# A change to a kernel

A Trainium2 kernel in raw Bass. Each change is traced through the code before it is run; then its result is given, and at the end why.

## The inputs

From the reference program:

~~~python
kernel_name = 'mk_vit_tower_postln_d1_tok_img1024_r4_a9d4b1'
~~~

The reference program's inputs, by name, type and shape:

~~~text
x: float32 [64, 3, 96, 96]
L0_tok_g1: float32 [768]
L0_tok_b1: float32 [768]
L0_tok_W_mlp: float32 [768, 256]
L0_tok_b_mlp: float32 [256]
L0_tok_g2: float32 [256]
L0_tok_b2: float32 [256]
L0_attn_w_qkv: float32 [256, 768]
L0_attn_w_o: float32 [256, 256]
L0_attn_log_xi: float32 [16]
L0_ffn_gate_w: float32 [64, 256]
L0_ffn_gate_bias: float32 [64]
L0_ffn_eg_w: float32 [64, 128, 256]
L0_ffn_eu_w: float32 [64, 128, 256]
L0_ffn_ed_w: float32 [64, 256, 128]
L0_ffn_sg_w: float32 [256, 256]
L0_ffn_su_w: float32 [256, 256]
L0_ffn_sd_w: float32 [256, 256]
~~~

## The kernel

This version passes the check below. Parts that the changes do not touch are left out, as marked.

~~~python
from contextlib import ExitStack
import concourse.bass as bass
from concourse import mybir
F32 = mybir.dt.float32
U32 = mybir.dt.uint32
I32 = mybir.dt.int32
ALU = mybir.AluOpType
ACT = mybir.ActivationFunctionType
AX = mybir.AxisListType
ENG = mybir.EngineType
P = 128
IMAGES, SEQ = 64, 36
TOK = IMAGES * SEQ
TILES = TOK // P
PATCH = 768
PC = PATCH // P
D = 256
DC = D // P
HEADS, DH = 16, 16
HALF = HEADS // 2
CI = 8
CHUNKS = IMAGES // CI
CT = CI * SEQ
PAIRS = CI // 2
QP = 64 + SEQ
TRI = 3
GROUPS = -(-HEADS // TRI)
SETUP = PAIRS
VW = DH + 1
EXPERTS, INTER = 64, 128
NGROUP, TOPG, TOPK = 8, 4, 6
SHARED = 256
TOK_EPS = -1e-05
LN_EPS = 1e-05
MASKED = -1e30
# ... lines 36 to 42 stand in the diff
E_TILES = -(-((TOK * TOPK + EXPERTS * (P - 1)) // P) // SUMS) * SUMS
W_SLOTS = 8
T_OFF, T_EXPERT, T_SLOT, T_LOAD, T_COLS = 0, 1, 2, 3, 4
CONST_AT = {}
_n = 0
for _name, _w in (("ident", P), ("k_heads", HALF), ("v_heads", HEADS), ("cos", SEQ), ("sin", SEQ),
                  ("causal", SEQ), ("dist", SEQ), ("decays", HEADS), ("experts", EXPERTS), ("groups", NGROUP),
                  ("before", P), ("ones", P), ("region", EXPERTS), ("tile", 2), ("pad_row", ROW)):
    CONST_AT[_name] = (_n, _w)
    _n += _w
CONST_W = _n
SHARED_W = 2 * HALF * CT + CI * D + CI * HEADS * VW + 4 * CT
HEAD_ORDER = [h for h in range(HEADS) if h >> 1 & 1] + [h for h in range(HEADS) if not h >> 1 & 1]
def wait(eng, sem, value):
    if isinstance(value, int) and value <= 0:
        return
    eng.wait_ge(sem, value)
# ... lines 60 to 68 left out
def walk(eng, tiles, steps, slots=2, peel=0, begin=None):
    lag = max(l for _, l in steps)
    head = max(peel, slots * -(-(slots + lag) // slots))
    loops = (tiles - head) // slots
    def at(s, base, first, last):
        for step, l in steps:
            slot = (s - l) % slots
            visit = base + (s - l - slot) // slots
            if first and visit < 0 or last and visit * slots + slot >= tiles:
                continue
            step(visit * slots + slot, visit, slot)
    for s in range(head):
        at(s, 0, True, False)
    with eng.Fori(head // slots, head // slots + loops) as visit:
        if begin:
            begin(visit)
        for s in range(slots):
            at(s, visit, False, False)
    for s in range(head + slots * loops, tiles + lag):
        at(s, 0, False, True)
def program(nc, patches, w_tok, rows, b1_col, g1_col, w_q, w_k, w_qs, w_ks, w_v, w_o, gate_w, log_xi,
# ... lines 90 to 96 left out
    with ExitStack() as ctx:
        def sb(name, shape, dt=F32):
            return ctx.enter_context(nc.sbuf_tensor(name, shape, dt))
        def sem(name):
            return ctx.enter_context(nc.semaphore(name))
        banks = [ctx.enter_context(nc.psum_tensor(f"bank{i}", [P, 512], F32)) for i in range(8)]
        cst = sb("cst", [P, CONST_W])
        k_of = {n: cst[:, a:a + w] for n, (a, w) in CONST_AT.items()}
        ident = k_of["ident"]
        wt = sb("wt", [P, PC, D])
        wtg = sb("wtg", [P, PC, D])
        g1s = sb("g1s", [P, PC])
        b1s = sb("b1s", [P, PC])
        brow = sb("brow", [P, 3 * D + EXPERTS])
        tok_bias = sb("tok_bias", [P, D])
        g2b, b2b = brow[:, D:2 * D], brow[:, 2 * D:3 * D]
        gate_b = brow[:, 3 * D:]
        wq, wk, wqs, wks = sb("wq", [P, DC, D]), sb("wk", [P, DC, D]), sb("wqs", [P, DC, P]), sb("wks", [P, DC, P])
        wv, wo = sb("wv", [P, DC, D]), sb("wo", [P, DC, D])
        gw = sb("gw", [P, DC, EXPERTS])
        wsh = sb("wsh", [P, DC, 2 * SHARED])
# ... lines 118 to 120 left out
        minus_half = sb("minus_half", [P, 1])
        hT = sb("hT", [P, DC, TOK])
        big = ctx.enter_context(ExitStack())
        names = ("steps_settled pool_settled pe_settled sp_settled consts_in weights_in tok_w_in small_in late_in "
                 "half_set wtg_ready bias_mm tok_bias_ready xi_exp xi_rec bias_set "
                 "x_stats x_var x_rstd x_normed x_turned xT_out tok_mm "
                 "h_sum h_stats h_var h_rstd h_normed h_scaled h_ready h_turned hT_out v_mm v_out "
                 "qk_mm k_mul q_mul k_rot q_rot kexp_out q_out v_masked p_zero "
                 "scores_mm biased maxed shifted exped p_turned pT_act pT_dve pv_mm sum_inv attended "
                 "a_turned aT_out wo_mm r_sum r_stats r_var r_rstd h2_ready h2_turned h2T_out "
                 "gate_mm gate_sig score route_steps "
                 "top_inv h2_copied chosen ranked place "
                 "rows_ready counted counts_start zeros_set ids_made kept_h2 "
                 "tab slots_set table_set table_out table_in ends_out pads_out pads_out_pool sums_zeroed "
                 "sh_up_mm sh_silu sh_act sh_down_mm sh_added "
                 "x_turned_e xT_out_e meta up_mm silu act_ready act_turned actT_out down_mm y_ready "
                 "f_pairs f_first f_pool f_sum f_stats f_var f_rstd f_ready").split()
        S = {n: sem(n) for n in names}
        x_in, h_stored, v_stored = ([sem(f"{n}{u}") for u in range(A_SLOTS)] for n in ("x_in", "h_stored", "v_stored"))
        vrep_in, a_stored = [sem(f"vrep_in{r}") for r in range(PAIRS)], [sem(f"a_stored{u}") for u in range(2)]
        a_in, h_in = ([sem(f"{n}{u}") for u in range(2)] for n in ("a_in", "h_in"))
# ... lines 142 to 156 stand in the diff
        def carve(start, shape, letters):
            size = 1
            for n in shape:
                size *= n
            flat = shared[:, start:start + size]
# ... lines 162 to 171 stand in the diff
        vbd, _n = carve(_n, [PAIRS, 2, HEADS, VW], "r i h w")
        tmp, _n = carve(_n, [4, CT], "n t")
        assert _n <= SHARED_W
        sc = sb("sc", [P, 2, HEADS, SEQ])
        mx = sb("mx", [P, 2, HEADS])
        pr = sb("pr", [P, 2, HEADS * SEQ])
        pT = sb("pT", [P, 2, GROUPS, P])
        si = sb("si", [P, 2, HEADS])
        ao = sb("ao", [P, 2, D])
        ai = sb("ai", [P, 2, D])
        hi = sb("hi", [P, 2, D])
        aT = sb("aT", [P, 2, DC, P])
        h2Ts = sb("h2Ts", [P, 2, DC, P])
        h2 = sb("h2", [P, 2, D])
        dsp = sb("dsp", [P, 2, TOPK, ROW])
# ... lines 187 to 200 left out
        ids = sb("ids", [P, TILES], U32)
        zeros = sb("zeros", [P, D])
        acc = sb("acc", [P, TILES, D])
        kexp = [kexp0, acc[:, :, :].rearrange("p t d -> p (t d)")[:, 0:2 * HALF * CT].rearrange("p (a h t) -> p a h t", a=2, h=HALF)]
        sha, _n = carve(W_SLOTS * 3 * D, [SHARED // P, 2, 3 * P], "m a n")
# ... lines 206 to 212 left out
        moe, _n = carve(0, [W_SLOTS, 3 * D], "w n")
        xe = sb("xe", [P, SUMS, ROW])
        xeT = sb("xeT", [P, 2, DC, P])
        meta = sb("meta", [P, SUMS, 2])
        ids2 = sb("ids2", [P, SUMS], U32)
        sg = sb("sg", [P, 2, INTER])
        ae = sb("ae", [P, 2, INTER])
        aeT = sb("aeT", [P, 2, P])
        ye = sb("ye", [P, SUMS, D])
        si4, _n = carve(0, [E_SLOTS, SUMS, D], "u k d")
        assert _n <= SHARED_W
        of, _n = carve(_n, [E_SLOTS, D], "u d")
        block = ctx.enter_context(nc.Block())
        def rows_of(dram, t):
            return dram[bass.ds(t * P, P), :] if not isinstance(t, int) else dram[t * P:(t + 1) * P, :]
        def part_of(dram, t, rows):
            return dram[bass.ds(t * rows, rows), :] if not isinstance(t, int) else dram[t * rows:(t + 1) * rows, :]
        def cols_of(ap, t):
            return ap[:, :, bass.ds(t * P, P)] if not isinstance(t, int) else ap[:, :, t * P:(t + 1) * P]
# ... lines 232 to 238 stand in the diff
            with eng.Fori(first // 4, past // 4) as e:
                _, some_ends = nc.values_load_multi_w_load_instructions(
                    ends[0:1, bass.ds(4 * e, 4)], engines=(engine,), min_val=0, max_val=SPARE - P,
                    skip_runtime_bounds_check_because="an expert has at most TOK rows in its region of TOK + P")
                for end in some_ends:
                    eng.dma_start(sent[bass.ds(end, P), :], k_of["pad_row"]).then_inc(S[signal], 16)
        def table_row(n):
            return table[0:1, n * T_COLS:(n + 1) * T_COLS] if isinstance(n, int) else table[0:1, bass.ds(n * T_COLS, T_COLS)]
        BLOCKS = TILES // 3
        @block.sync
        def _(sp):
            sp.dma_start(cst[:, :], consts).then_inc(S["consts_in"], 16)
            sp.dma_start(g1s[:, :], g1_col).then_inc(S["tok_w_in"], 16)
            sp.dma_start(b1s[:, :], b1_col).then_inc(S["tok_w_in"], 16)
            sp.dma_start(wt[:, :, :], w_tok).then_inc(S["tok_w_in"], 16)
            sp.dma_start(brow[:, :], rows.to_broadcast([P, 3 * D + EXPERTS])).then_inc(S["small_in"], 16)
            sp.dma_start(xi[:, :], log_xi.to_broadcast([P, HEADS])).then_inc(S["small_in"], 16)
            def load_x(t, n, u):
                wait(sp, S["x_turned"], t - A_SLOTS + 1)
                sp.dma_start(xs[:, u, :], rows_of(patches, t)).then_inc(x_in[u], 16)
# ... lines 259 to 274 stand in the diff
                for c in range(TRI):
                    sp.dma_start(vrep[c * SEQ:(c + 1) * SEQ, u % PAIRS, :, :],
                                 part_of(v_dram, t, 2 * SEQ).rearrange("(i k) d -> k i d", k=SEQ)).then_inc(vrep_in[u % PAIRS], 16)
            def zero_sums(t, n, u):
                rows = SUMS * (TOK + P) // (IMAGES // 2)
                sp.dma_start(part_of(sums, t, rows).rearrange("(t p) d -> p t d", t=4),
                             zeros[0:rows // 4, :].rearrange("p (a d) -> p a d", a=1).to_broadcast([rows // 4, 4, D])).then_inc(S["sums_zeroed"], 16)
            def store_a(t, n, u):
                sp.wait_ge(S["attended"], t + 1)
                for i in range(2):
                    sp.dma_start(part_of(a_dram, 2 * t + i, SEQ), ao[64 * i:64 * i + SEQ, u % 2, :]).then_inc(a_stored[u % 2], 16)
            walk_pairs(sp, [(load_v, 0), (zero_sums, 0), (store_a, SETUP + 2)])
            for u in range(2):
                sp.wait_ge(a_stored[u], 16 * 2 * CHUNKS * PAIRS // 2)
            def load_c(t, n, u):
# ... lines 290 to 293 left out
            walk(sp, TILES, [(load_c, 0)])
            sp.wait_ge(S["ends_out"], 1)
            for u in range(2):
                sp.wait_ge(rows_sent[u], 16 * TOPK * (TILES // 2))
# ... lines 298 to 315 left out
            walk(sp, E_TILES, [(load_e, 0)], SUMS, peel=W_SLOTS)
            for k in range(SUMS):
                sp.wait_ge(y_added[k], 16 * (E_TILES // SUMS))
            def load_sums(t, n, u):
                wait(sp, S["f_sum"], t - E_SLOTS + 1)
                each = sums.rearrange("(k n) d -> n k d", k=SUMS)
                rows = each[bass.ds(t * P, P), :, :] if not isinstance(t, int) else each[t * P:(t + 1) * P, :, :]
                sp.dma_start(si4[:, u, :, :], rows).then_inc(sums_in[u], 16)
            walk(sp, TILES, [(load_sums, 0)], E_SLOTS)
            for u in range(E_SLOTS):
                sp.wait_ge(o_stored[u], 16 * in_slot(u))
        @block.gpsimd
        def _(pool):
            pool.memset(minus_half[:, :], -0.5).then_inc(S["half_set"], 1)
            pool.memset(pr[:, :, :], 0.0).then_inc(S["p_zero"], 1)
            pool.memset(zeros[:, :], 0.0).then_inc(S["zeros_set"], 1)
# ... lines 332 to 341 stand in the diff
                pool.wait_ge(S["h_normed"], t + 1)
# ... lines 343 to 352 stand in the diff
            pool.tensor_copy(vbd[0:TRI * SEQ, :, :, :, DH].rearrange("p r i h -> p (r i) h"),
                             v_mask.rearrange("p (a h) -> p a h", a=1).to_broadcast([TRI * SEQ, CI, HEADS]))
            def mask_v(t, n, u):
                r = u % PAIRS
                pool.wait_ge(vrep_in[r], 16 * TRI * (2 * n + u // PAIRS + 1))
                wait(pool, S["pv_mm"], t - PAIRS + 1)
                for i in range(2):
                    last = pool.tensor_tensor(
                        vbd[0:TRI * SEQ, r, i, :, 0:DH], vrep[0:TRI * SEQ, r, i, :].rearrange("p (h d) -> p h d", h=HEADS),
                        v_mask.rearrange("p (h a) -> p h a", a=1).to_broadcast([TRI * SEQ, HEADS, DH]), ALU.mult)
                last.then_inc(S["v_masked"], 1)
            def shift(t, n, u):
                pool.wait_ge(S["maxed"], t + 1)
                pool.tensor_tensor(sc[0:QP, u % 2, :, :], sc[0:QP, u % 2, :, :],
                                   mx[0:QP, u % 2, :].rearrange("p (h a) -> p h a", a=1).to_broadcast([QP, HEADS, SEQ]),
                                   ALU.subtract).then_inc(S["shifted"], 1)
# ... lines 369 to 376 left out
            walk(pool, TILES, [(power("r_var", "r_rstd", ve, rs), 1), (send, 5)])
            pool.wait_ge(S["ends_out"], 1)
            for u in range(2):
                pool.wait_ge(rows_sent[u], 16 * TOPK * (TILES // 2))
# ... lines 381 to 390 left out
            def add_y(n, v, u):
                pool.wait_ge(S["y_ready"], n + 1)
                wait(pool, y_added[u], 16 * v)
                settled(pool, S["pool_settled"])
                pool.indirect_dma_start(sums, bass.IndirectOffsetOnAxis(ap=ids2[:, u:u + 1], axis=0),
                                        ye[:, u, :], None, compute_op=ALU.add).then_inc(y_added[u], 16)
            pool.wait_ge(S["sums_zeroed"], 16 * (IMAGES // 2))
            walk(pool, E_TILES, [(meta_out, 1), (add_y, 4)], SUMS)
            def f_pool(t, n, u):
                pool.wait_ge(sums_in[u], 16 * (n + 1))
                pool.tensor_tensor(si4[:, u, 2, :], si4[:, u, 2, :], si4[:, u, 3, :], ALU.add).then_inc(S["f_pool"], 1)
            walk(pool, TILES, [(f_pool, 0), (power("f_var", "f_rstd", ve, rs), 1)], E_SLOTS)
        @block.scalar
        def _(act):
            act.wait_ge(S["small_in"], 32)
# ... lines 406 to 428 stand in the diff
                c, k_out = 2 * n + u // PAIRS, kexp[u // PAIRS]
                if u % PAIRS == 1:
                    act.wait_ge(S["k_rot"], c + 1)
                    wait(act, S["scores_mm"], (c - 1) * PAIRS)
                    for h in range(HALF):
                        last = act.activation(k_out[:, 0, h, :], krot[:, :], ACT.Copy, scale=k_of["k_heads"][:, h:h + 1])
                    last.then_inc(S["kexp_out"], 1)
                if u % PAIRS == 3:
                    act.wait_ge(S["qk_mm"], 3 * c + 3)
                    for h in range(HALF):
                        act.activation(k_out[:, 1, h, :], banks[7][:, 0:CT], ACT.Copy, scale=k_of["k_heads"][:, h:h + 1])
                    act.activation(qT[:, u // PAIRS, 1, :], banks[6][:, 0:CT], ACT.Copy).then_inc(S["q_out"], 1)
            def exps(t, n, u):
                act.wait_ge(S["shifted"], t + 1)
                wait(act, S["p_turned"], t - 1)
                act.activation(pr[0:QP, u % 2, :], sc[0:QP, u % 2, :, :], ACT.Exp).then_inc(S["exped"], 1)
            def pT_out(t, n, u):
                act.wait_ge(S["p_turned"], t + 1)
                wait(act, S["pv_mm"], t - 1)
                act.activation(pT[0:TRI * SEQ, u % 2, 0:4, 0:QP], banks[2][0:TRI * SEQ, 0:4 * QP].rearrange("p (g q) -> p g q", g=4),
                               ACT.Copy).then_inc(S["pT_act"], 1)
            walk_pairs(act, [(spread_k, 0), (pT_out, SETUP + 1), (exps, SETUP)])
            def aT_out(t, n, u):
                act.wait_ge(S["a_turned"], t + 1)
                wait(act, S["wo_mm"], t - 1)
                act.activation(aT[:, u, :, :], banks[0][:, 0:D], ACT.Copy).then_inc(S["aT_out"], 1)
            def h2T_out(t, n, u):
                act.wait_ge(S["h2_turned"], t + 1)
                wait(act, S["gate_mm"], t - 1)
                turned = banks[2][:, 0:D].rearrange("p (c k) -> p c k", c=DC)
                act.activation(h2Ts[:, u, :, :], turned, ACT.Copy)
                act.activation(cols_of(hT, t), turned, ACT.Copy).then_inc(S["h2T_out"], 1)
# ... lines 461 to 464 left out
            def keep_h2(t, n, u):
                act.wait_ge(S["h2_ready"], t + 1)
                act.activation(at(acc, t), h2[:, u, :], ACT.Copy).then_inc(S["kept_h2"], 1)
            def copy_h2(t, n, u):
                act.wait_ge(S["kept_h2"], t + 1)
                wait(act, rows_sent[u], 16 * TOPK * n)
                row = acc[:, bass.ds(t, 1), :] if not isinstance(t, int) else acc[:, t:t + 1, :]
                act.activation(dsp[:, u, :, 0:D], row.to_broadcast([P, TOPK, D]), ACT.Copy).then_inc(S["h2_copied"], 1)
            walk(act, TILES, [(h2T_out, 2), (aT_out, 0), (keep_h2, 2), (gate_out, 2), (copy_h2, 4)])
# ... lines 474 to 479 left out
            def xeT_out(n, v, u):
                act.wait_ge(S["x_turned_e"], n + 1)
                wait(act, S["up_mm"], n - 1)
                act.activation(xeT[:, u % 2, :, :], banks[u % 2][:, 0:D], ACT.Copy).then_inc(S["xT_out_e"], 1)
# ... lines 484 to 487 left out
            def aeT_out(n, v, u):
                act.wait_ge(S["act_turned"], n + 1)
                wait(act, S["down_mm"], n - 1)
                act.activation(aeT[:, u % 2, :], banks[4 + u % 2][:, 0:P], ACT.Copy).then_inc(S["actT_out"], 1)
            walk(act, E_TILES, [(silu, 2), (aeT_out, 3), (xeT_out, 0)], SUMS)
# ... lines 493 to 495 left out
            walk(act, TILES, [(store_o, 0)], E_SLOTS)
        @block.vector
        def _(dve):
            dve.wait_ge(S["tok_w_in"], 48)
            for c in range(PC):
                last = dve.tensor_scalar(wtg[:, c, :], wt[:, c, :], g1s[:, c:c + 1], None, ALU.mult)
            last.then_inc(S["wtg_ready"], 1)
            dve.wait_ge(S["small_in"], 32)
            dve.wait_ge(S["bias_mm"], 1)
            dve.tensor_tensor(tok_bias[:, :], banks[7][:, 0:D], brow[:, 0:D], ALU.add).then_inc(S["tok_bias_ready"], 1)
            dve.wait_ge(S["tok_bias_ready"], 1)
            dve.wait_ge(S["xi_exp"], 1)
            dve.wait_ge(S["consts_in"], 16)
            dve.reciprocal(xi[:, :], xi[:, :]).then_inc(S["xi_rec"], 1)
            dve.wait_ge(S["xi_rec"], 1)
            dve.tensor_tensor(xi[:, :], xi[:, :], k_of["decays"], ALU.mult).then_inc(S["xi_rec"], 1)
            dve.wait_ge(S["xi_rec"], 2)
            for h in range(HEADS):
# ... lines 514 to 553 stand in the diff
                return ap.rearrange("p (i k) -> p i k", i=CI)
            def rotate(t, n, u):
                c = 2 * n + u // PAIRS
                if u % PAIRS > 1:
                    return
                table = ("cos", "sin")
                mul, done, out = (("k_mul", "k_rot", krot[:, :]), ("q_mul", "q_rot", qT[:, u // PAIRS, 0, :]))[u % PAIRS]
                part = tmp[:, 2 * (u % PAIRS):2 * (u % PAIRS) + 2, :]
                dve.wait_ge(S["qk_mm"], 3 * c + 1 + u % PAIRS)
                wait(dve, S[done], c)
                for k in range(2):
                    dve.tensor_tensor(images(part[:, k, :]), images(banks[6 + k][:, 0:CT]), per_image(k_of[table[k]]), ALU.mult).then_inc(S[mul], 1)
                dve.wait_ge(S[mul], 2 * c + 2)
                if u % PAIRS == 0:
                    wait(dve, S["kexp_out"], c)
                else:
                    wait(dve, S["scores_mm"], (c - 1) * PAIRS)
                dve.tensor_tensor(out, part[:, 0, :], part[:, 1, :], ALU.add).then_inc(S[done], 1)
            def soft(t, n, u):
                dve.wait_ge(S["scores_mm"], t + 1)
                wait(dve, S["exped"], t - 1)
                for half in range(2):
                    last = dve.scalar_tensor_tensor(
# ... lines 577 to 579 left out
                        op0=ALU.mult, op1=ALU.add)
# ... lines 581 to 588 left out
            def divide(t, n, u):
# ... lines 590 to 594 left out
                dve.tensor_tensor(ao[0:QP, u % 2, :].rearrange("p (h d) -> p h d", h=HEADS), o[:, :, 0:DH],
                                  si[0:QP, u % 2, :].rearrange("p (h a) -> p h a", a=1).to_broadcast([QP, HEADS, DH]),
                                  ALU.mult).then_inc(S["attended"], 1)
            walk_pairs(dve, [(soft, SETUP), (rotate, 0), (pT_out, SETUP + 1), (divide, SETUP + 2)])
            def r_sum(t, n, u):
                dve.wait_ge(S["wo_mm"], t + 1)
                dve.wait_ge(h_in[u], 16 * (n + 1))
                dve.tensor_tensor(hl[:, u, :], banks[1][:, 0:D], hi[:, u, :], ALU.add).then_inc(S["r_sum"], 1)
            r_bn, r_aggr, r_eps = norm_steps(lambda u: [hl[:, u, :]], st2, mv2, ve, LN_EPS, "r_stats", "r_var")
# ... lines 604 to 606 left out
            def r_norm(t, n, u):
# ... lines 608 to 610 left out
                dve.tensor_scalar(h2[:, u, :], hl[:, u, :], mv2[:, u, 0:1], rs[:, u, :], ALU.subtract, ALU.mult).then_inc(S["h2_ready"], 1)
# ... lines 612 to 618 left out
            def add_bias(t, n, u):
                dve.wait_ge(S["gate_sig"], t + 1)
                dve.tensor_tensor(rt[:, u, 1, :], rt[:, u, 0, :], gate_b, ALU.add).then_inc(S["score"], 1)
# ... lines 622 to 636 left out
            def group_mask(t, n, u):
                after(4, t)
                dve.tensor_reduce(gm[:, u, 0, :], geq[:, u, :, :].rearrange("p j g -> p g j"), AX.X, ALU.add).then_inc(S["route_steps"], 1)
            def mask_scores(t, n, u):
                after(5, t)
                dve.tensor_tensor(by_group(rt[:, u, 2, :]), by_group(rt[:, u, 1, :]), beside(gm[:, u, 0, :], 2, [NGROUP, EXPERTS // NGROUP]),
                                  ALU.mult).then_inc(S["route_steps"], 1)
# ... lines 644 to 651 left out
            def top_sum(t, n, u):
                after(7, t)
                dve.tensor_reduce(tsum[:, u, 0:1], t8[:, u, 0:TOPK], AX.X, ALU.add).then_inc(S["route_steps"], 1)
# ... lines 655 to 658 left out
            def top_eps(t, n, u):
                after(9, t)
                dve.tensor_scalar(tsum[:, u, 1:2], tsum[:, u, 0:1], 1e-8, None, ALU.add).then_inc(S["top_inv"], 1)
            def choose(t, n, u):
                after(10, t)
                wait(dve, S["ranked"], t - 1)
                dve.tensor_reduce(chosen[:, u, :], teq[:, u, :, :].rearrange("p j g -> p g j"), AX.X, ALU.add).then_inc(S["chosen"], 1)
# ... lines 666 to 668 left out
            def count(t, n, u):
                dve.wait_ge(S["ranked"], t + 1)
                dve.tensor_tensor(place[:, u, :], banks[4 + u][:, 0:EXPERTS], counts[:, u, :], ALU.add).then_inc(S["place"], 1)
                dve.tensor_tensor(counts[:, 1 - u, :], banks[4 + u][:, EXPERTS:2 * EXPERTS], counts[:, u, :], ALU.add).then_inc(S["counted"], 1)
            def place_all(t, n, u):
                dve.wait_ge(S["place"], 4 * t + 1)
                dve.wait_ge(S["counted"], t + 1)
                dve.tensor_tensor(place[:, u, :], place[:, u, :], k_of["region"], ALU.add).then_inc(S["place"], 1)
            def place_chosen(t, n, u):
                dve.wait_ge(S["place"], 4 * t + 2)
                dve.tensor_tensor(tpl[:, u, :, :], teq[:, u, :, :], beside(place[:, u, :], 1, [TOPK, EXPERTS]), ALU.mult).then_inc(S["place"], 1)
            def place_sum(t, n, u):
                dve.wait_ge(S["place"], 4 * t + 3)
                dve.tensor_reduce(dest[:, u, :], tpl[:, u, :, :], AX.X, ALU.add).then_inc(S["place"], 1)
            def finish_rows(t, n, u):
# ... lines 684 to 686 left out
                i = ids[:, t:t + 1] if isinstance(t, int) else ids[:, bass.ds(t, 1)]
                dve.tensor_copy(dsp[:, u, :, D + 1].bitcast(U32), i.to_broadcast([P, TOPK]))
                dve.tensor_scalar(dsp[:, u, :, D], t8[:, u, 0:TOPK], tsum[:, u, 0:1], None, ALU.mult)
# ... lines 690 to 692 left out
            walk(dve, TILES, [(r_sum, 1), (add_bias, 3), (r_start, 1), (group_max, 3), (r_aggr, 1), (group_top, 3), (r_eps, 1),
# ... lines 694 to 696 left out
            def shared_out(b):
                for m in range(SHARED // P):
# ... lines 699 to 701 left out
                    dve.tensor_tensor(sha[:, m, 1, :], sha[:, m, 0, :], banks[2 * m + 1][:, 0:3 * P], ALU.mult).then_inc(S["sh_act"], 1)
                dve.wait_ge(S["sh_down_mm"], b + 1)
                for c in range(3):
                    tile = 3 * b + c
                    last = dve.tensor_tensor(acc[:, tile, :], banks[4 + 2 * (b % 2) + c // 2][:, (c % 2) * D:(c % 2 + 1) * D], acc[:, tile, :], ALU.add)
# ... lines 707 to 714 left out
            then(dve.tensor_tensor(begin, cnt, k_of["region"], ALU.add))
            then(dve.tensor_copy(ends[:, :], begin[0:1, :]))
            dve.sem_inc(S["ends_out"], 1)
            dve.wait_ge(S["kept_h2"], TILES)
            then(dve.tensor_scalar(tiles, cnt, float(P - 1), None, ALU.add))
# ... lines 720 to 723 left out
            then(dve.tensor_tensor_scan(until, tiles, tiles, 0.0, ALU.add, ALU.bypass))
            then(dve.tensor_tensor(start, until, tiles, ALU.subtract))
            for b in range(2):
# ... lines 727 to 730 left out
                then(dve.tensor_reduce(v[0], part[0], AX.X, ALU.add))
                then(dve.tensor_tensor(part[1], part[0], tiles, ALU.mult))
                then(dve.tensor_reduce(v[1], part[1], AX.X, ALU.add))
                then(dve.scalar_tensor_tensor(out=part[2], in0=start, scalar=n, in1=some, op0=ALU.is_le, op1=ALU.mult))
                then(dve.tensor_reduce(v[2], part[2], AX.X, ALU.add))
                then(dve.scalar_tensor_tensor(out=part[3], in0=start, scalar=n, in1=some, op0=ALU.is_equal, op1=ALU.mult))
                then(dve.tensor_reduce(v[3], part[3], AX.X, ALU.add))
                then(dve.tensor_tensor(v[4], n, v[1], ALU.subtract))
                then(dve.tensor_scalar(v[4], v[4], float(P), None, ALU.mult))
                then(dve.tensor_scalar(v[5], v[0], float(CAP), None, ALU.mult))
                then(dve.tensor_tensor(v[4], v[4], v[5], ALU.add))
# ... lines 742 to 753 left out
            def act_out(n, v, u):
                dve.wait_ge(S["silu"], n + 1)
                wait(dve, S["act_turned"], n - 1)
                dve.tensor_tensor(ae[:, u % 2, :], sg[:, u % 2, :], banks[2 + u % 2][:, INTER:2 * INTER], ALU.mult).then_inc(S["act_ready"], 1)
            def y_out(n, v, u):
# ... lines 759 to 761 left out
                dve.tensor_scalar(ids2[:, u:u + 1], meta[:, u, 1:2].bitcast(U32), u * (TOK + P), None, ALU.add)
                dve.tensor_scalar(ye[:, u, :], banks[6 + u % 2][:, 0:D], meta[:, u, 0:1], None, ALU.mult).then_inc(S["y_ready"], 1)
            walk(dve, E_TILES, [(act_out, 2), (y_out, 4)], SUMS)
            dve.wait_ge(S["sh_added"], BLOCKS)
            def f_pairs(t, n, u):
                dve.wait_ge(sums_in[u], 16 * (n + 1))
                dve.tensor_tensor(si4[:, u, 0, :], si4[:, u, 0, :], si4[:, u, 1, :], ALU.add).then_inc(S["f_pairs"], 1)
            def f_first(t, n, u):
                dve.wait_ge(S["f_pairs"], t + 1)
                dve.tensor_tensor(hl[:, u % 2, :], at(acc, t), si4[:, u, 0, :], ALU.add).then_inc(S["f_first"], 1)
            def f_sum(t, n, u):
                dve.wait_ge(S["f_first"], t + 1)
                dve.wait_ge(S["f_pool"], t + 1)
                dve.tensor_tensor(hl[:, u % 2, :], hl[:, u % 2, :], si4[:, u, 2, :], ALU.add).then_inc(S["f_sum"], 1)
            f_bn, f_aggr, f_eps = norm_steps(lambda u: [hl[:, u % 2, :]], st2, mv2, ve, LN_EPS, "f_stats", "f_var")
            def f_start(t, n, u):
                dve.wait_ge(S["f_sum"], t + 1)
                f_bn(t, n, u)
            def f_norm(t, n, u):
# ... lines 781 to 787 stand in the diff
            for c in range(PC):
                last = pe.matmul(banks[7][:, 0:D], b1s[:, c:c + 1].to_broadcast([P, P]), wt[:, c, :], start=(c == 0), stop=(c == PC - 1))
            last.then_inc(S["bias_mm"], 1)
            pe.wait_ge(S["wtg_ready"], 1)
            pe.wait_ge(S["consts_in"], 16)
            def turn_x(t, n, u):
                pe.wait_ge(S["x_normed"], t + 1)
                wait(pe, S["xT_out"], t)
                for c in range(PC):
                    last = pe.transpose(banks[c // 3][:, (c % 3) * P:(c % 3 + 1) * P], xs[:, u, c * P:(c + 1) * P], ident)
# ... lines 798 to 823 stand in the diff
            pe.wait_ge(S["xT_out"], TILES)
            def project_qk(t, n, u):
                c, r = 2 * n + u // PAIRS, u % PAIRS
                if r == 3:
                    return
                if r == 0:
                    wait(pe, S["q_out"], c)
                else:
                    pe.wait_ge(S[("k_mul", "q_mul")[r - 1]], 2 * c + 2)
                for b, w, half in (((6, wk, 0), (7, wks, 0)), ((6, wq, 0), (7, wqs, 0)), ((6, wq, 1), (7, wk, 1)))[r]:
                    for d in range(DC):
                        tokens = hT[:, d, c * CT:(c + 1) * CT] if isinstance(c, int) else hT[:, d, bass.ds(c * CT, CT)]
                        last = pe.matmul(banks[b][:, 0:CT], w[:, d, half * P:(half + 1) * P], tokens, start=(d == 0), stop=(d == DC - 1))
                last.then_inc(S["qk_mm"], 1)
            def scores(t, n, u):
# ... lines 839 to 850 left out
            def turn(t, n, u):
# ... lines 852 to 854 left out
                for g in range(GROUPS):
                    w = min(TRI, HEADS - TRI * g) * SEQ
                    b, k = (2, g) if g < 4 else (3, g - 4)
                    last = pe.transpose(banks[b][0:w, k * QP:(k + 1) * QP], pr[0:QP, u % 2, g * TRI * SEQ:g * TRI * SEQ + w], ident[0:QP, 0:QP])
# ... lines 859 to 878 left out
            def turn_a(t, n, u):
                pe.wait_ge(a_in[u], 16 * (n + 1))
                wait(pe, S["aT_out"], t)
                for c in range(DC):
                    last = pe.transpose(banks[0][:, c * P:(c + 1) * P], ai[:, u, c * P:(c + 1) * P], ident)
                last.then_inc(S["a_turned"], 1)
            def project(t, n, u):
                pe.wait_ge(S["aT_out"], t + 1)
                wait(pe, S["r_sum"], t)
                for c in range(DC):
                    last = pe.matmul(banks[1][:, 0:D], aT[:, u, c, :], wo[:, c, :], start=(c == 0), stop=(c == DC - 1))
                last.then_inc(S["wo_mm"], 1)
            def turn_h2(t, n, u):
                pe.wait_ge(S["h2_ready"], t + 1)
                wait(pe, S["h2T_out"], t)
                for c in range(DC):
                    last = pe.transpose(banks[2][:, c * P:(c + 1) * P], h2[:, u, c * P:(c + 1) * P], ident)
                last.then_inc(S["h2_turned"], 1)
            def gate(t, n, u):
                pe.wait_ge(S["h2T_out"], t + 1)
                wait(pe, S["gate_sig"], t)
                for c in range(DC):
                    last = pe.matmul(banks[3][:, 0:EXPERTS], h2Ts[:, u, c, :], gw[:, c, :], start=(c == 0), stop=(c == DC - 1))
# ... lines 902 to 907 left out
            walk(pe, TILES, [(rank, 4), (turn_h2, 2), (turn_a, 0), (gate, 2), (project, 0)])
            pe.wait_ge(S["h2T_out"], TILES)
            pe.wait_ge(S["gate_sig"], TILES)
            pe.wait_ge(S["counted"], TILES)
# ... lines 912 to 919 left out
            for b in range(BLOCKS):
                for m in range(SHARED // P):
                    wait(pe, S["sh_act"], 2 * b + m - 1)
                    for up in range(2):
                        for c in range(DC):
                            w = (up * (SHARED // P) + m) * P
                            last = pe.matmul(banks[2 * m + up][:, 0:3 * P], wsh[:, c, w:w + P], hT[:, c, b * 3 * P:(b + 1) * 3 * P],
                                             start=(c == 0), stop=(c == DC - 1))
# ... lines 928 to 934 left out
            def turn_xe(n, v, u):
                pe.wait_ge(rows_in[u], 16 * (v + 1))
                wait(pe, S["xT_out_e"], n - 1)
                for c in range(DC):
                    last = pe.transpose(banks[u % 2][:, c * P:(c + 1) * P], xe[:, u, c * P:(c + 1) * P], ident)
                last.then_inc(S["x_turned_e"], 1)
            of_tiles = {}
            def load_slots(v):
                settled(pe, S["pe_settled"])
                _, slots = nc.values_load_multi_w_load_instructions(
                    slot_row[0:1, bass.ds((v - 1) * SUMS, 2 * SUMS)], engines=(ENG.PE,), min_val=0, max_val=W_SLOTS - 1,
                    skip_runtime_bounds_check_because=CLAMPED)
                of_tiles.update({k - SUMS: slot for k, slot in enumerate(slots)})
            def weights(n, place, cols):
                if isinstance(n, int):
# ... lines 950 to 954 left out
            def up(n, v, u):
# ... lines 956 to 959 left out
                for c in range(DC):
                    last = pe.matmul(banks[2 + u % 2][:, 0:2 * INTER], xeT[:, u % 2, c, :], w[:, c * 2 * INTER:(c + 1) * 2 * INTER],
                                     start=(c == 0), stop=(c == DC - 1))
                last.then_inc(S["up_mm"], 1)
            def turn_act(n, v, u):
                pe.wait_ge(S["act_ready"], n + 1)
                wait(pe, S["actT_out"], n - 1)
                pe.transpose(banks[4 + u % 2][:, 0:P], ae[:, u % 2, :], ident).then_inc(S["act_turned"], 1)
# ... lines 968 to 971 left out
            walk(pe, E_TILES, [(up, 2), (turn_act, 3), (turn_xe, 0), (down, 4)], SUMS, begin=load_slots)
def shape_constants():
# ... lines 974 to 979 left out
    put("ident", p == np.arange(P)[None])
# ... lines 981 to 1004 left out
def kernel(**inputs):
# ... lines 1006 to 1009 left out
    def chunks(w):
        return np.ascontiguousarray(w.reshape(w.shape[0] // P, P, -1).transpose(1, 0, 2))
    x = g["x"]
    b, ch, hh, ww = x.shape
    patches = x.reshape(b, ch, hh // 16, 16, ww // 16, 16).transpose(0, 2, 4, 3, 5, 1).reshape(TOK, PATCH)
# ... lines 1015 to 1020 left out
    up = np.concatenate([eg, eu], axis=2).reshape(EXPERTS, DC, P, 2 * INTER).transpose(0, 2, 1, 3).reshape(EXPERTS, P, 2 * D)
    w_moe = np.concatenate([up, ed], axis=2)
    arrays = {
        "patches": patches, "w_tok": chunks(g["L0_tok_W_mlp"]),
        "rows": np.concatenate([g["L0_tok_b_mlp"], g["L0_tok_g2"], g["L0_tok_b2"], g["L0_ffn_gate_bias"]])[None],
        "b1_col": g["L0_tok_b1"].reshape(PC, P).T, "g1_col": g["L0_tok_g1"].reshape(PC, P).T,
# ... lines 1027 to 1033 left out
    for name, a in arrays.items():
        arrays[name] = np.ascontiguousarray(a)
        aps[name] = nc.dram_tensor(name, a.shape, mybir.dt.from_np(a.dtype), kind="ExternalInput").ap()
# ... lines 1037 to 1040 left out
~~~

## The check

Each version is built for the chip and then run in the instruction-level simulator with its race detector on. The run must end, and the outputs must be finite and agree with the reference within bounds. A version can fail by a data race, a semaphore race, a deadlock, NaN or inf, wrong values, a read of memory that it has not written, or a refusal by the build. The simulator fills memory that was never written with NaN and refuses most reads of bytes that still belong to an earlier tile.

## Change 1, to the kernel above

~~~diff
--- before.py
+++ after.py
@@ -36,7 +36,7 @@
 ROW = D + 2
 CAP = TOK + P
 SPARE = EXPERTS * CAP
-A_SLOTS = 4
+A_SLOTS = 3
 SUMS = 4
 POOL_PADS = 20
 E_SLOTS = 4
@@ -142,15 +142,15 @@
         o_stored, sums_in = ([sem(f"{n}{u}") for u in range(E_SLOTS)] for n in ("o_stored", "sums_in"))
         rows_sent = [sem(f"rows_sent{u}") for u in range(2)]
         w_in, rows_in, y_added = ([sem(f"{n}{u}") for u in range(SUMS)] for n in ("w_in", "rows_in", "y_added"))
-        hl = sb("hl", [P, 2, D])
-        st2 = sb("st2", [P, 2, 6])
-        mv2 = sb("mv2", [P, 2, 2])
-        ve = sb("ve", [P, 2, 1])
-        rs = sb("rs", [P, 2, 1])
-        st = sb("st", [P, 2, 2, 6])
-        mv = sb("mv", [P, 2, 2])
-        ve2 = sb("ve2", [P, 2, 1])
-        rs2 = sb("rs2", [P, 2, 1])
+        hl = sb("hl", [P, A_SLOTS, D])
+        st2 = sb("st2", [P, A_SLOTS, 6])
+        mv2 = sb("mv2", [P, A_SLOTS, 2])
+        ve = sb("ve", [P, A_SLOTS, 1])
+        rs = sb("rs", [P, A_SLOTS, 1])
+        st = sb("st", [P, A_SLOTS, 2, 6])
+        mv = sb("mv", [P, A_SLOTS, 2])
+        ve2 = sb("ve2", [P, A_SLOTS, 1])
+        rs2 = sb("rs2", [P, A_SLOTS, 1])
         qT = sb("qT", [P, 2, 2, CT])
         krot = sb("krot", [P, CT])
         shared = sb("shared", [P, SHARED_W])
@@ -162,10 +162,10 @@
             names = letters.split()
             return flat.rearrange(f"p ({letters}) -> p {letters}", **dict(zip(names[1:], shape[1:]))), start + size
         xs, _n = carve(0, [A_SLOTS, PATCH], "u n")
-        xT, _n = carve(_n, [2, PC, P], "u c n")
+        xT, _n = carve(_n, [A_SLOTS, PC, P], "u c n")
         hs, _n = carve(_n, [A_SLOTS, D], "u n")
         vs, _n = carve(_n, [A_SLOTS, D], "u n")
-        hTs, _n = carve(_n, [2, DC, P], "u c n")
+        hTs, _n = carve(_n, [A_SLOTS, DC, P], "u c n")
         assert _n <= SHARED_W
         kexp0, _n = carve(0, [2, HALF, CT], "a h t")
         vrep, _n = carve(_n, [PAIRS, 2, D], "r i d")
@@ -232,7 +232,7 @@
         def at(ap, t):
             return ap[:, bass.ds(t, 1), :].rearrange("p a b -> p (a b)") if not isinstance(t, int) else ap[:, t, :]
         def in_slot(u):
-            return (TILES - u + 3) // 4
+            return (TILES - u + E_SLOTS - 1) // E_SLOTS
         def walk_pairs(eng, steps):
             walk(eng, IMAGES // 2, steps, 2 * PAIRS)
         def pads_out(eng, engine, first, past, signal):
@@ -259,16 +259,16 @@
                 if isinstance(t, int) and t == 1:
                     for dst, src in ((wv, w_v), (wq, w_q), (wk, w_k), (wqs, w_qs), (wks, w_ks)):
                         sp.dma_start(dst[:, :, :], src).then_inc(S["weights_in"], 16)
-                if isinstance(t, int) and t == A_SLOTS:
+                if isinstance(t, int) and t == 2 * A_SLOTS:
                     for dst, src in ((wo, w_o), (gw, gate_w), (wsh, w_shared), (dsh, d_shared)):
                         sp.dma_start(dst[:, :, :], src).then_inc(S["late_in"], 16)
             def store_h(t, n, u):
                 sp.wait_ge(S["h_ready"], t + 1)
                 sp.dma_start(rows_of(h_dram, t), hs[:, u, :]).then_inc(h_stored[u], 16)
-            walk(sp, TILES, [(load_x, 0), (store_h, 3)], A_SLOTS)
+            walk(sp, TILES, [(load_x, 0), (store_h, 4)], A_SLOTS)
             for u in range(A_SLOTS):
-                sp.wait_ge(v_stored[u], 16 * in_slot(u))
-                sp.wait_ge(h_stored[u], 16 * in_slot(u))
+                sp.wait_ge(v_stored[u], 16 * (TILES // A_SLOTS))
+                sp.wait_ge(h_stored[u], 16 * (TILES // A_SLOTS))
             sp.wait_ge(S["zeros_set"], 1)
             def load_v(t, n, u):
                 wait(sp, S["v_masked"], t - PAIRS + 1)
@@ -332,10 +332,10 @@
             pool.memset(counts[:, 0, :], 0.0).then_inc(S["counts_start"], 1)
             pool.iota(ids[:, :], [[P, TILES]], base=0, channel_multiplier=1).then_inc(S["ids_made"], 1)
             pool.wait_ge(S["half_set"], 1)
-            def power(name_in, name_out, src, dst):
+            def power(name_in, name_out, src, dst, slots=2):
                 def step(t, n, u):
                     pool.wait_ge(S[name_in], t + 1)
-                    pool.tensor_tensor(dst[:, u % 2, :], src[:, u % 2, :], minus_half[:, :], ALU.pow).then_inc(S[name_out], 1)
+                    pool.tensor_tensor(dst[:, u % slots, :], src[:, u % slots, :], minus_half[:, :], ALU.pow).then_inc(S[name_out], 1)
                 return step
             pool.wait_ge(S["small_in"], 32)
             def h_affine(t, n, u):
@@ -343,10 +343,10 @@
                 wait(pool, h_stored[u], 16 * n)
                 wait(pool, S["h_turned"], t - A_SLOTS + 1)
                 settled(pool, S["pool_settled"])
-                pool.tensor_tensor(hs[:, u, :], hl[:, u % 2, :], g2b, ALU.mult).then_inc(S["h_scaled"], 1)
+                pool.tensor_tensor(hs[:, u, :], hl[:, u, :], g2b, ALU.mult).then_inc(S["h_scaled"], 1)
                 pool.wait_ge(S["h_scaled"], t + 1)
                 pool.tensor_tensor(hs[:, u, :], hs[:, u, :], b2b, ALU.add).then_inc(S["h_ready"], 1)
-            walk(pool, TILES, [(power("x_var", "x_rstd", ve, rs), 0), (power("h_var", "h_rstd", ve2, rs2), 2), (h_affine, 2)], A_SLOTS)
+            walk(pool, TILES, [(power("x_var", "x_rstd", ve, rs, A_SLOTS), 0), (power("h_var", "h_rstd", ve2, rs2, A_SLOTS), 3), (h_affine, 3)], A_SLOTS)
             v_mask = k_of["v_heads"][0:TRI * SEQ, :]
             pool.wait_ge(S["consts_in"], 16)
             pool.wait_ge(vrep_in[0], 16 * TRI)
@@ -406,23 +406,23 @@
             act.activation(xi[:, :], xi[:, :], ACT.Exp).then_inc(S["xi_exp"], 1)
             def x_out(t, n, u):
                 act.wait_ge(S["x_turned"], t + 1)
-                wait(act, S["tok_mm"], t - 1)
+                wait(act, S["tok_mm"], t - A_SLOTS + 1)
                 for c in range(2):
-                    last = act.activation(xT[:, u % 2, 3 * c:3 * c + 3, :], banks[c][:, 0:3 * P], ACT.Copy)
+                    last = act.activation(xT[:, u, 3 * c:3 * c + 3, :], banks[c][:, 0:3 * P], ACT.Copy)
                 last.then_inc(S["xT_out"], 1)
             def hT_out(t, n, u):
                 act.wait_ge(S["h_turned"], t + 1)
-                wait(act, S["v_mm"], t - 1)
-                turned = banks[4 + u % 2][:, 0:D].rearrange("p (c k) -> p c k", c=DC)
-                act.activation(hTs[:, u % 2, :, :], turned, ACT.Copy)
+                wait(act, S["v_mm"], t - A_SLOTS + 1)
+                turned = banks[5][:, 0:D].rearrange("p (c k) -> p c k", c=DC)
+                act.activation(hTs[:, u, :, :], turned, ACT.Copy)
                 act.activation(cols_of(hT, t), turned, ACT.Copy).then_inc(S["hT_out"], 1)
             def v_out(t, n, u):
                 act.wait_ge(S["v_mm"], t + 1)
                 wait(act, v_stored[u], 16 * n)
-                act.activation(vs[:, u, :], banks[6 + u % 2][:, 0:D], ACT.Copy).then_inc(S["v_out"], 1)
+                act.activation(vs[:, u, :], banks[6][:, 0:D], ACT.Copy).then_inc(S["v_out"], 1)
                 act.wait_ge(S["v_out"], t + 1)
                 act.dma_start(rows_of(v_dram, t), vs[:, u, :]).then_inc(v_stored[u], 16)
-            walk(act, TILES, [(hT_out, 3), (v_out, 4), (x_out, 0)], A_SLOTS)
+            walk(act, TILES, [(hT_out, 4), (v_out, 5), (x_out, 0)], A_SLOTS)
             act.wait_ge(S["consts_in"], 16)
             act.wait_ge(S["p_zero"], 1)
             def spread_k(t, n, u):
@@ -514,40 +514,40 @@
                 last = dve.scalar_tensor_tensor(out=bias[:, h, :], in0=k_of["dist"], scalar=xi[:, h:h + 1],
                                                 in1=k_of["causal"], op0=ALU.mult, op1=ALU.add)
             last.then_inc(S["bias_set"], 1)
-            def norm_steps(srcs, stats, mean_var, var_eps, eps, s_stats, s_var):
+            def norm_steps(srcs, stats, mean_var, var_eps, eps, s_stats, s_var, slots=2):
                 def bn(t, n, u):
                     parts = srcs(u)
                     for k, src in enumerate(parts):
-                        last = dve.bn_stats(stats[:, u % 2, k, :] if len(parts) > 1 else stats[:, u % 2, :], src)
+                        last = dve.bn_stats(stats[:, u % slots, k, :] if len(parts) > 1 else stats[:, u % slots, :], src)
                     last.then_inc(S[s_stats], 1)
                 def aggregate(t, n, u):
                     dve.wait_ge(S[s_stats], 2 * t + 1)
                     settled(dve, S["steps_settled"])
-                    both = stats[:, u % 2]
-                    dve.bn_aggr(mean_var[:, u % 2, :], both.rearrange("p a b -> p (a b)") if len(both.shape) > 2 else both).then_inc(S[s_stats], 1)
+                    both = stats[:, u % slots]
+                    dve.bn_aggr(mean_var[:, u % slots, :], both.rearrange("p a b -> p (a b)") if len(both.shape) > 2 else both).then_inc(S[s_stats], 1)
                 def add_eps(t, n, u):
                     dve.wait_ge(S[s_stats], 2 * t + 2)
-                    dve.tensor_scalar(var_eps[:, u % 2, :], mean_var[:, u % 2, 1:2], eps, None, ALU.add).then_inc(S[s_var], 1)
+                    dve.tensor_scalar(var_eps[:, u % slots, :], mean_var[:, u % slots, 1:2], eps, None, ALU.add).then_inc(S[s_var], 1)
                 return bn, aggregate, add_eps
-            x_bn, x_aggr, x_eps = norm_steps(lambda u: [xs[:, u, 0:PATCH // 2], xs[:, u, PATCH // 2:]], st, mv, ve, TOK_EPS, "x_stats", "x_var")
-            h_bn, h_aggr, h_eps = norm_steps(lambda u: [hl[:, u % 2, :]], st2, mv2, ve2, TOK_EPS, "h_stats", "h_var")
+            x_bn, x_aggr, x_eps = norm_steps(lambda u: [xs[:, u, 0:PATCH // 2], xs[:, u, PATCH // 2:]], st, mv, ve, TOK_EPS, "x_stats", "x_var", A_SLOTS)
+            h_bn, h_aggr, h_eps = norm_steps(lambda u: [hl[:, u, :]], st2, mv2, ve2, TOK_EPS, "h_stats", "h_var", A_SLOTS)
             def x_start(t, n, u):
                 dve.wait_ge(x_in[u], 16 * (n + 1))
                 x_bn(t, n, u)
             def x_norm(t, n, u):
                 dve.wait_ge(S["x_rstd"], t + 1)
-                dve.tensor_scalar(xs[:, u, :], xs[:, u, :], mv[:, u % 2, 0:1], rs[:, u % 2, :], ALU.subtract, ALU.mult).then_inc(S["x_normed"], 1)
+                dve.tensor_scalar(xs[:, u, :], xs[:, u, :], mv[:, u, 0:1], rs[:, u, :], ALU.subtract, ALU.mult).then_inc(S["x_normed"], 1)
             def h_sum(t, n, u):
                 dve.wait_ge(S["tok_mm"], t + 1)
-                wait(dve, S["h_scaled"], t - 1)
-                dve.tensor_tensor(hl[:, u % 2, :], banks[2 + u % 2][:, 0:D], tok_bias[:, :], ALU.add).then_inc(S["h_sum"], 1)
+                wait(dve, S["h_scaled"], t - A_SLOTS + 1)
+                dve.tensor_tensor(hl[:, u, :], banks[2 + u][:, 0:D], tok_bias[:, :], ALU.add).then_inc(S["h_sum"], 1)
             def h_start(t, n, u):
                 dve.wait_ge(S["h_sum"], t + 1)
                 h_bn(t, n, u)
             def h_norm(t, n, u):
                 dve.wait_ge(S["h_rstd"], t + 1)
-                dve.tensor_scalar(hl[:, u % 2, :], hl[:, u % 2, :], mv2[:, u % 2, 0:1], rs2[:, u % 2, :], ALU.subtract, ALU.mult).then_inc(S["h_normed"], 1)
-            walk(dve, TILES, [(x_start, 0), (h_sum, 2), (x_aggr, 0), (h_start, 2), (x_eps, 0), (h_aggr, 2), (h_eps, 2), (x_norm, 0), (h_norm, 2)], A_SLOTS)
+                dve.tensor_scalar(hl[:, u, :], hl[:, u, :], mv2[:, u, 0:1], rs2[:, u, :], ALU.subtract, ALU.mult).then_inc(S["h_normed"], 1)
+            walk(dve, TILES, [(x_start, 0), (h_sum, 3), (x_aggr, 0), (h_start, 3), (x_eps, 0), (h_aggr, 3), (h_eps, 3), (x_norm, 0), (h_norm, 3)], A_SLOTS)
             def per_image(ap):
                 return ap.rearrange("p (a k) -> p a k", a=1).to_broadcast([P, CI, SEQ])
             def images(ap):
@@ -781,7 +781,7 @@
                 dve.wait_ge(S["f_rstd"], t + 1)
                 wait(dve, o_stored[u], 16 * n)
                 dve.tensor_scalar(of[:, u, :], hl[:, u % 2, :], mv2[:, u % 2, 0:1], rs[:, u % 2, :], ALU.subtract, ALU.mult).then_inc(S["f_ready"], 1)
-            walk(dve, TILES, [(f_first, 1), (f_pairs, 0), (f_sum, 1), (f_norm, 2), (f_start, 1), (f_aggr, 1), (f_eps, 1)], E_SLOTS)
+            walk(dve, TILES, [(f_first, 1), (f_pairs, 0), (f_sum, 1), (f_start, 1), (f_norm, 2), (f_aggr, 1), (f_eps, 1)], E_SLOTS)
         @block.tensor
         def _(pe):
             pe.wait_ge(S["tok_w_in"], 48)
@@ -798,26 +798,25 @@
                 last.then_inc(S["x_turned"], 1)
             def tok(t, n, u):
                 pe.wait_ge(S["xT_out"], t + 1)
-                wait(pe, S["h_sum"], t - 1)
+                wait(pe, S["h_sum"], t - A_SLOTS + 1)
                 for c in range(PC):
-                    last = pe.matmul(banks[2 + u % 2][:, 0:D], xT[:, u % 2, c, :], wtg[:, c, :], start=(c == 0), stop=(c == PC - 1))
+                    last = pe.matmul(banks[2 + u][:, 0:D], xT[:, u, c, :], wtg[:, c, :], start=(c == 0), stop=(c == PC - 1))
                 last.then_inc(S["tok_mm"], 1)
             def turn_h(t, n, u):
                 pe.wait_ge(S["h_ready"], t + 1)
-                wait(pe, S["hT_out"], t - 1)
+                wait(pe, S["hT_out"], t)
                 for c in range(DC):
-                    last = pe.transpose(banks[4 + u % 2][:, c * P:(c + 1) * P], hs[:, u, c * P:(c + 1) * P], ident)
+                    last = pe.transpose(banks[5][:, c * P:(c + 1) * P], hs[:, u, c * P:(c + 1) * P], ident)
                 last.then_inc(S["h_turned"], 1)
             def values(t, n, u):
                 pe.wait_ge(S["hT_out"], t + 1)
-                wait(pe, S["v_out"], t - 1)
+                wait(pe, S["v_out"], t)
                 if isinstance(t, int) and t == 0:
                     pe.wait_ge(S["weights_in"], 16 * 5)
-                    pe.wait_ge(S["tok_bias_ready"], 1)
                 for c in range(DC):
-                    last = pe.matmul(banks[6 + u % 2][:, 0:D], hTs[:, u % 2, c, :], wv[:, c, :], start=(c == 0), stop=(c == DC - 1))
+                    last = pe.matmul(banks[6][:, 0:D], hTs[:, u, c, :], wv[:, c, :], start=(c == 0), stop=(c == DC - 1))
                 last.then_inc(S["v_mm"], 1)
-            walk(pe, TILES, [(turn_h, 3), (values, 4), (turn_x, 0), (tok, 1)], A_SLOTS)
+            walk(pe, TILES, [(turn_h, 4), (values, 5), (turn_x, 0), (tok, 1)], A_SLOTS)
             pe.wait_ge(S["hT_out"], TILES)
             pe.wait_ge(S["v_out"], TILES)
             pe.wait_ge(S["h_sum"], TILES)
~~~

### Trace

1. Hunks in order.
- `A_SLOTS` goes from 4 to 3.
- `hl, st2, mv2, ve, rs, st, mv, ve2, rs2` get 3 slots; `xT`, `hTs` get 3 slots in `shared`.
- `in_slot` is rewritten with `E_SLOTS`.
- SP: the late weights load moves to `t == 6`; `store_h` lag 4; final waits `16 * (TILES // A_SLOTS)`.
- Pool: `power` takes `slots`; `h_affine` reads `hl[:, u]`; lags 3.
- ACT: `x_out` and `hT_out` index by `u` and wait on `t - 2`; banks 5 and 6 become single; lags 4 and 5.
- DVE: `norm_steps` takes `slots`; `h_sum` reads `banks[2 + u]`; h steps at lag 3.
- DVE final walk: `f_start` moves before `f_norm`.
- PE: `tok` writes `banks[2 + u]`; `turn_h` bank 5; `values` bank 6, without the `tok_bias_ready` wait; lags 4 and 5.

2. Space and counts. `SHARED_W` = 4608 + 2048 + 2176 + 1152 = 9984 words. The carve takes 2304 + 2304 + 768 + 768 + 768 = 6912, so the assert holds. The small tensors grow by a little over 1 KiB per partition; the total cannot be formed. TILES = 18, each of 3 slots gets 6 tiles, and `16 * 6` = 96 is exact. `in_slot` with `E_SLOTS` = 4 equals the old formula.

3. Walk shapes, `head = slots * ceil((slots + lag) / slots)`. SP: lag 4, head 9, loops 3, tail 18..21. Is `t == 6` an integer trip? Head covers s = 0..8, so the `late_in` DMAs are issued once. PE and ACT: lag 5, head 9, loops 3, tail 18..22. Pool and DVE: lag 3, head 6, loops 4, tail 18..20. In a loop, the smallest visit for lag 5 is PE visit 3, s = 0: slot 1, visit 3 + (−5 − 1)//3 = 1, tile 4 = 9 − 5. `values` at t = 0 falls on s = 5, inside the head.

4. Can the walks deadlock? DVE step s: `x_start(s)` needs load s, which needs `x_turned ≥ s − 2` (PE step s − 3). `h_sum(s−3)` needs `tok(s−3)` from PE step s − 2 and `h_scaled ≥ s − 5` from Pool step s − 3. Pool step s runs power x(s), power h(s−3), `h_affine(s−3)`; DVE issues `x_eps`, `h_eps` before `x_norm`, `h_norm`, matching that order. `h_affine(t)` needs `store_h(t−3)`, at SP step t + 1, behind `load_x(t+1)`, which needs `turn_x(t−2)`; all earlier. PE step s: `turn_h(s−4)` needs Pool step s − 1; `values(s−5)` needs `hT_out(s−5)` (ACT step s − 1) and `v_out(s−6)` (ACT step s − 1); `turn_x(s)` needs DVE step s; `tok(s−1)` needs `x_out(s−1)` and `h_sum(s−4)` (DVE step s − 1). SP step s + 1 loads x(s+1) after `store_h(s−4)`, needing Pool step s − 1. No wait points forward into a cycle.

5. PSUM banks of this phase: 0, 1 for `turn_x`, 2, 3, 4 for `tok`, 5, 6. `tok(t)` reuses the bank of tile t − 3 and waits `h_sum ≥ t − 2`, which counts tiles 0..t − 3. `turn_h(t)` waits `hT_out ≥ t`, set on the second read of bank 5 by tile t − 1; both reads of tile t − 1 are on ACT. `values(t)` waits `v_out ≥ t`, set on the copy out of bank 6. Each reuse is closed by these lines.

6. The dropped `tok_bias_ready` wait guarded bank 7, which `values` no longer writes. The next writer of bank 7 is `project_qk`, behind `pe.wait_ge(S["h_sum"], TILES)`; DVE ran `dve.wait_ge(S["tok_bias_ready"], 1)` before any `h_sum`, so the order survives.

7. SBUF slots across engines. `xT` slot reuse: `tok_mm ≥ t − 2` covers tile t − 3. `hTs`: `v_mm ≥ t − 2` likewise. `hl`: `h_scaled ≥ t − 2` covers Pool's read of t − 3. `hs`: `h_stored[u] ≥ 16n` and `h_turned ≥ t − 2`. `rs` written by Pool for tile t after `x_var ≥ t + 1`; DVE's `x_start(t)` waited on load t, behind `x_turned ≥ t − 2`, behind `x_normed` of t − 3, so `x_norm(t−3)` has finished with `rs` and `mv`. `mv2`, `rs2`: `h_sum(t)` waits `h_scaled ≥ t − 2`, which follows `h_normed` of t − 3. `ve2`: `h_norm(t−3)` waited `h_rstd`. Every slot is written under its name before its first read.

8. Later phases index these tensors by `u` of 2 slots or `u % 2`; slots 0 and 1 remain and are written by those phases. `stats[:, u % slots]` keeps its rank.

9. Final DVE walk, new order at step s: `f_first(s−1)`, `f_pairs(s)`, `f_sum(s−1)`, `f_start(s−1)`, `f_norm(s−2)`, `f_aggr`, `f_eps`. `f_norm(t)` reads `hl[:, u % 2]` and increments `f_ready`. The next writer of that slot is `f_first(t+2)` at step t + 3, whose only wait is `f_pairs ≥ t + 3`. `f_pairs(t+2)` is issued at step t + 2 before `f_norm(t)`, so that wait says nothing about `f_norm(t)`. What else orders the read before the write?

10. In the old order `f_norm(t)` preceded `f_start(t+1)`, and `f_aggr` waited on `f_stats`, an increment issued after `f_norm`. In the new order `bn` precedes `f_norm`, so `f_stats ≥ 2t + 1` does not cover it. Two lines follow `f_norm(t)` in the same step. `aggregate` runs `settled(dve, S["steps_settled"])`; its body lies in lines 60 to 68, left out. `add_eps(t+1)` waits `f_stats ≥ 2(t+1) + 2`, set on completion of `bn_aggr(t+1)`, which was issued after `f_norm(t)`. The Trainium skill, "PSUM — Partial Sum Buffer", states that the VectorE queue is strict FIFO, and "VectorE: DVE Perf Modes" warns only of read-after-write between unsynchronised neighbours. A completed later `bn_aggr` on the same queue, waited on before `f_first(t+2)`, puts `f_norm(t)` behind it. With t = 0: `f_norm(0)` at step 2, `add_eps(1)` waits `f_stats ≥ 4`, then `f_first(2)` writes slot 0 at step 3.

11. Other neighbours there. `f_start(t+1)` writes `st2` slot (t+1) % 2 and reads the other `hl` slot than `f_norm(t)`. `f_aggr(t+1)` writes `mv2` slot (t+1) % 2, last read by `f_norm(t−1)` one step earlier, behind the same `add_eps` wait. Pool writes `rs` for t + 2 after `f_var ≥ t + 3`, issued at step t + 3, after that wait. `ve` slot of t is rewritten by `f_eps(t+2)` after `f_norm(t)` waited `f_rstd ≥ t + 1`.

12. Weighing. No certain fault was found: waits, counts, banks and the carve agree. The riskiest new access is `f_first(t+2)` overwriting `hl` after the moved `f_norm(t)`, closed by `dve.wait_ge(S[s_stats], 2 * t + 2)` in `add_eps`. Smaller risks are the SBUF total and the left-out lines of later phases. The forecast is a pass.

Verdict before the run: it passes the check (chance of passing: 80 in 100).

### Result

The version passed the check.

## Why change 1 passed

A near version failed with a data race:

~~~text
PsumBankConflict: PSUM bank conflict (core 0): DVE READ(bank2) and the earlier PE WRITE(bank2) both use PSUM bank 2, partitions 0-31, and nothing orders them: the earlier instruction is PE instruction #36 and engine DVE is only synchronized with PE instructions through #24.
Prior Instruction I-5207 :  PE Matmult out=[dt.float32@bank2_set+256:[[512, 128], [1, 256]]] in=[dt.float32@wtg_set+1280:[[1536, 128], [1, 256]], dt.float32@shared_set+3712:[[9984, 128], [1, 128]]] start_tensor_calc=False stop_tensor_calc=True tile_size=(128, 128) tile_position=(0, 0)  update:S[tok_mm]++1
[cut]
~~~

From that version to this one (the hunks that bear on the fault; 2 others are left out):

~~~diff
--- before.py
+++ after.py
@@ -232,6 +232,4 @@
         def at(ap, t):
             return ap[:, bass.ds(t, 1), :].rearrange("p a b -> p (a b)") if not isinstance(t, int) else ap[:, t, :]
-        def third(bank, u):
-            return banks[bank + u // 2][:, (u % 2) * D:(u % 2 + 1) * D]
         def in_slot(u):
             return (TILES - u + E_SLOTS - 1) // E_SLOTS
@@ -543,5 +541,5 @@
                 dve.wait_ge(S["tok_mm"], t + 1)
                 wait(dve, S["h_scaled"], t - A_SLOTS + 1)
-                dve.tensor_tensor(hl[:, u, :], third(2, u), tok_bias[:, :], ALU.add).then_inc(S["h_sum"], 1)
+                dve.tensor_tensor(hl[:, u, :], banks[2 + u][:, 0:D], tok_bias[:, :], ALU.add).then_inc(S["h_sum"], 1)
             def h_start(t, n, u):
                 dve.wait_ge(S["h_sum"], t + 1)
@@ -803,20 +801,19 @@
                 wait(pe, S["h_sum"], t - A_SLOTS + 1)
                 for c in range(PC):
-                    last = pe.matmul(third(2, u), xT[:, u, c, :], wtg[:, c, :], start=(c == 0), stop=(c == PC - 1))
+                    last = pe.matmul(banks[2 + u][:, 0:D], xT[:, u, c, :], wtg[:, c, :], start=(c == 0), stop=(c == PC - 1))
                 last.then_inc(S["tok_mm"], 1)
             def turn_h(t, n, u):
                 pe.wait_ge(S["h_ready"], t + 1)
-                wait(pe, S["hT_out"], t - A_SLOTS + 1)
+                wait(pe, S["hT_out"], t)
                 for c in range(DC):
-                    last = pe.transpose(third(4, u)[:, c * P:(c + 1) * P], hs[:, u, c * P:(c + 1) * P], ident)
+                    last = pe.transpose(banks[5][:, c * P:(c + 1) * P], hs[:, u, c * P:(c + 1) * P], ident)
                 last.then_inc(S["h_turned"], 1)
             def values(t, n, u):
                 pe.wait_ge(S["hT_out"], t + 1)
-                wait(pe, S["v_out"], t - A_SLOTS + 1)
+                wait(pe, S["v_out"], t)
                 if isinstance(t, int) and t == 0:
                     pe.wait_ge(S["weights_in"], 16 * 5)
-                    pe.wait_ge(S["tok_bias_ready"], 1)
                 for c in range(DC):
-                    last = pe.matmul(third(6, u), hTs[:, u, c, :], wv[:, c, :], start=(c == 0), stop=(c == DC - 1))
+                    last = pe.matmul(banks[6][:, 0:D], hTs[:, u, c, :], wv[:, c, :], start=(c == 0), stop=(c == DC - 1))
                 last.then_inc(S["v_mm"], 1)
             walk(pe, TILES, [(turn_h, 4), (values, 5), (turn_x, 0), (tok, 1)], A_SLOTS)
~~~

The exposed place is the token matmul output. With three slots `tok(t)` waits on `h_sum` at `t - A_SLOTS + 1`, a wait that does not cover the reads of tiles t − 2 and t − 1. That is safe because `banks[2 + u]` gives each slot a whole bank: 2, 3, 4. The rule comes from the message and from the Trainium skill, "PSUM — Partial Sum Buffer": two engines must be ordered per bank and quadrant, even on disjoint columns.

The near version's `third(2, u)` put slots 0 and 1 in the two halves of bank 2. I-5207 writes `bank2_set+256`, reads `shared_set+3712` (2304 + 768 + 5·128: `xT` slot 1, chunk 5) and increments `tok_mm`. Counting the six bias matmuls first and then six instructions for each `turn_x` and each `tok`, PE #24 ends `tok(0)` and #36 ends `tok(1)`. The DVE read is therefore likely `h_sum(0)`, which waited only for `tok_mm` ≥ 1, while the `h_sum` wait of `tok(1)` is −1 and skipped.

The starting kernel was protected by `banks[2 + u % 2]` with a wait at `t - 1`. The transposes and value matmuls now share single banks 5 and 6, and their PE waits are tightened to `t`. No chip run is shown.

The trace in hindsight. Step 5 decided it: one bank per `tok` slot, and waits at `t` on banks 5 and 6. The counts in steps 2 to 4 recompute as written. Step 10 says the VectorE page "warns only of read-after-write"; it also describes a hang between two Vector instructions with no wait between them. Step 10 also inferred completion order from a FIFO queue, with the body of `settled` left out, and step 8 rested partly on left-out lines. Step 12 ranked the `hl` overwrite as riskiest, while the near run failed on bank 2. The pass settles the SBUF total, the left-out phases and that overwrite for the simulator; on the chip it was not run.

To carry over. When a slot count grows and PSUM outputs are reassigned, map each slot to its bank and check that the producer's wait covers the last reader of that bank, not merely of those columns. Where two slots share a bank and quadrant, one engine's write of one slot must be ordered against another engine's read of the other, even on disjoint columns.
